# A change to a kernel

A Trainium2 kernel in raw Bass. Each change is traced through the code before it is run; then its result is given, and at the end why.

## The inputs

From the reference program:

~~~python
kernel_name = 'mk_conv_attn_hybrid_d4_conv_nhwc128_r2_65a61b'
~~~

The reference program's inputs, by name, type and shape:

~~~text
x: float32 [2, 32, 32, 64]
L0_conv_w_in: float32 [256, 64]
L0_conv_conv_w: float32 [128, 1, 3, 3]
L0_conv_conv_b: float32 [128]
L0_conv_x_proj_w: float32 [4, 40, 128]
L0_conv_dt_w: float32 [4, 128, 8]
L0_conv_dt_b: float32 [4, 128]
L0_conv_A_logs: float32 [512, 16]
L0_conv_Ds: float32 [512]
L0_conv_ln_w: float32 [128]
L0_conv_ln_b: float32 [128]
L0_conv_w_out: float32 [64, 128]
L1_conv_Wf: float32 [64, 64]
L1_conv_bf: float32 [64]
L1_conv_Wi: float32 [64, 64]
L1_conv_bi: float32 [64]
L1_conv_Wd: float32 [64, 64]
L1_conv_bd: float32 [64]
L1_conv_A_real: float32 [32, 7, 7]
L1_conv_A_imag: float32 [32, 7, 7]
L1_conv_B_real: float32 [32, 7, 7]
L1_conv_B_imag: float32 [32, 7, 7]
L2_attn_w_in: float32 [384, 64]
L2_attn_w_out: float32 [64, 128]
L2_attn_b_out: float32 [64]
L2_attn_ln_w: float32 [64]
L2_ffn_router_w: float32 [64, 8]
L2_ffn_router_b: float32 [8]
L2_ffn_expert_w: float32 [8, 64, 64]
L2_ffn_expert_b: float32 [8, 64]
L3_attn_v_matrix: float32 [4, 8, 1, 64, 64]
L3_attn_q_matrix: float32 [4, 8, 1, 64, 64]
L3_ffn_sigma: float32 [16]
L3_ffn_phi: float32 [2048, 16]
L3_ffn_M_u: float32 [4, 3, 64, 64]
L3_ffn_M_phi_plus: float32 [4, 16, 64, 64]
L3_ffn_M_phi_minus: float32 [4, 16, 64, 64]
L3_ffn_log_weights: float32 [4]
L3_ffn_gumbel: float32 [4]
~~~

## The kernel

This version passes the check below. Parts that the changes do not touch are left out, as marked.

~~~python
from contextlib import ExitStack
import numpy as np
import concourse.bass as bass
from concourse import mybir
F32 = mybir.dt.float32
F32R = mybir.dt.float32r
ALU = mybir.AluOpType
ACT = mybir.ActivationFunctionType
AX = mybir.AxisListType
ADD, SUB, MUL, MAX, MIN = ALU.add, ALU.subtract, ALU.mult, ALU.max, ALU.min
P = 128
B, H, W, C = 2, 32, 32, 64
L = H * W
HALF = L // 2
DI, NS, RANK = 128, 16, 8
DIRS = (1, 2, 3, 0)
ND = len(DIRS)
GROUPS = DI // (P // NS)
# ... lines 19 to 27 left out
E = 8
LAYERS, LH = 4, 8
KF = 16
TAPS = 3
TOE = 2 * HALF + 1
SPANS = ((0, 64), (64, 128), (128, 256), (256, 512))
LOG_RATE_MAX, STEP_MIN = 69.0, 1e-28
# ... lines 35 to 41 stand in the diff
V_CONVB, V_D, V_LNW, V_LNB, V_BF, V_BI, V_BD, NVEC = 0, 1, 5, 6, 7, 9, 11, 13
R_BOUT, R_LNW, R_RB, R_LW, R_GU, NROW = 0, 64, 128, 136, 140, 144
STEPS = {
    "scalar": ("pick_exp", "k_exp", "q_exp", "k_tok_ready", "q_t_ready", "r_exp", "g_t_ready",
              "w_out_ready", "filters_out"),
    "vector": ("x2_ready", "pick_logits", "picked", "k_max", "q_shifted", "q_ready", "ctx_ready",
# ... lines 48 to 52 left out
def wait(engine, sem, value):
    if isinstance(value, int) and value <= 0:
        return
    engine.wait_ge(sem, value)
def program(nc, x_cm, consts, vec, rows, sel_c, w_in, conv_w, w_dt, w_bc, par, w_out, w_gate, ab, dft,
            w_qv, w_k, w_attn, w_router, w_expert, b_expert, v_t, q_t, phi, sigma, m_phi, m_u, out):
    with ExitStack() as ctx:
# ... lines 60 to 62 left out
        def sig(name):
            if name not in sems:
                sems[name] = ctx.enter_context(nc.semaphore(name))
            return sems[name]
# ... lines 67 to 69 left out
        def reach(name):
            engine, value = step_of(name)
            steps_made[engine] += 1
            assert steps_made[engine] == value, name
            return sig(engine + "_steps")
        def after(name):
            engine, value = step_of(name)
            return sig(engine + "_steps"), value
        ps = ctx.enter_context(nc.psum_tensor("ps", [P, 8, HALF], F32))
        def banks(a, n=2):
            return ps[:, a:a + n, :].rearrange("p a n -> p (a n)")
# ... lines 81 to 87 left out
        def con(name):
            return cst[:, CONST[name][0]:CONST[name][1]]
        ident = con("ident")
        sel = sb("sel", [P, 8, P], F32R)
        stack = sb("stack", [P, B, 2, 2, L], F32R)
        red = con("red").rearrange("p (v m) -> p v m", v=4)
        merge = con("merge").rearrange("p (h r m) -> p h r m", h=2, r=2)
        split = con("split").rearrange("p (r m) -> p r m", r=2)
        AREA = 36 * L + KF
        area = sb("area", [P, AREA])
        cut = [0]
        def take(n):
            a = cut[0]
            cut[0] += n
            assert cut[0] <= AREA, cut
            return area[:, a:a + n]
# ... lines 104 to 125 left out
        ab_sb = state[0:2 * KK, 4:6, :].rearrange("p s n -> p (s n)")[:, 9 * DI:9 * DI + P].rearrange(
            "p (f m) -> p f m", f=2)
        dft_sb = state[:, 6:8, :]
        cut[0] = 0
# ... lines 130 to 136 stand in the diff
        tail = cut[0]
        cut[0] = KF * TOE
        qv = take(4 * L).rearrange("p (u n) -> p u n", u=UN)
        q_e = take(2 * L)
        q_t_sb = take(2 * L)
        cut[0] = tail
        k_e = take(2 * L)
        w_qv_sb = take(2 * 256)
        w_k_sb = take(2 * P)
        w_attn_sb = take(C)
# ... lines 147 to 149 left out
        cut[0] = tail
        w_exp_sb = take(2 * 512)
        w_rt_sb = take(2 * E)
        b_exp_sb = take(UN * C)
        prod = take(2 * 512).rearrange("p (a n) -> p a n", a=2)
        gates = take(6 * P)
        cut[0] = tail
        v_sb = take(LAYERS * 512).rearrange("p (l n) -> p l n", l=LAYERS)
        q_sb = take(2 * LH * P).rearrange("p (a h m) -> p a h m", a=2, h=LH)
# ... lines 159 to 167 stand in the diff
        w_ar = take(4 * TAPS * P).rearrange("p (g a m) -> p g a m", g=4, a=TAPS)
        fin = ln_c
        z_gate = sb("z_gate", [P, B, L])
        w_gate_sb = sb("w_gate_sb", [P, 3, 2, 64])
        par_sb = sb("par_sb", [P, ND, 17])
        par_now = sb("par_now", [P, 16])
        bias_now = sb("bias_now", [P, 1])
# ... lines 175 to 180 stand in the diff
            count = [0]
            def link(ins, hold=True):
                count[0] += 1
                ins.then_inc(sem, 1)
                if hold:
                    engine.wait_ge(sem, count[0])
# ... lines 187 to 203 left out
        def ends(k, b):
            return isinstance(k, int) and k == ND - 1 and b == B - 1
        POOL_COLS = 160
        def recurrence(engine, link, cols):
# ... lines 208 to 216 left out
            engine.wait_ge(sig("gates_out"), 3)
# ... lines 218 to 221 left out
            engine.wait_ge(sig("gates_out"), 5)
# ... lines 223 to 243 left out
        def norm_dve(dve, link, n, src, dst):
# ... lines 245 to 250 left out
            dve.tensor_tensor(units(dst), units(ln_c), over(st_rstd, C), MUL).then_inc(sig("normed"), 1)
        def norm_act(act, link, n):
            act.wait_ge(sig("norm_centered"), n)
            act.activation(ln_q, ln_c, ACT.Square).then_inc(sig("norm_squares"), 1)
# ... lines 255 to 260 stand in the diff
            def load(name, dst, src):
                sp.dma_start(dst, src).then_inc(sig(name), 16)
            load("x_in", x_res[:], x_cm)
            load("consts_in", cst[:], consts)
            load("ab_in", ab_sb, ab)
            load("dft_in", dft_sb[0:2 * KK, :, :], dft)
# ... lines 267 to 275 left out
            load("phi_in", phi_sb, phi)
            load("sigma_in", sig_sb[:, 0:1], sigma)
            load("rows_in", rowb[:], rows.broadcast_to([P, NROW]))
            sp.wait_ge(sig("phi_scaled"), 1)
            sp.dma_start(phi_dram.ap(), phi_sb).then_inc(sig("phi_out"), 16)
            def restack(n, b):
                for what, (ready, parts) in enumerate((("delta_split", (ta, te)), ("u_split", (tu, tw)))):
                    wait(sp, sig(ready), n + 1)
                    if what == 0:
                        wait(sp, sig("units_spread"), GROUPS * (n - 1))
                    for part, src in enumerate(parts):
                        for half in range(2):
                            sp.dma_start(stack[64 * part:64 * part + 64, b, what, half, :].bitcast(F32),
                                         src[64 * half:64 * half + 64]).then_inc(sig("stacked"), 16)
# ... lines 290 to 302 stand in the diff
            load("b_exp_in", b_exp_sb, b_expert)
            for i in range(4):
                if i >= 2:
                    sp.wait_ge(sig("m_added"), i - 1)
                sp.dma_start(m_in[:, i % 2], m_phi[:, i]).then_inc(sig(f"m_in_{i % 2}"), 16)
            sp.wait_ge(*after("moe_done"))
            load("v_in", v_sb, v_t)
            for l in range(LAYERS):
                if l >= 2:
                    sp.wait_ge(sig("s_done"), l - 1)
                sp.dma_start(q_sb[:, l % 2], q_t[:, l]).then_inc(sig(f"q_in_{l % 2}"), 16)
            sp.wait_ge(*after("lin_done"))
            for i in range(4):
# ... lines 316 to 330 stand in the diff
            sp.wait_ge(sig("stored"), 32)
        @block.gpsimd
        def _(pool):
# ... lines 334 to 349 left out
            pool.tensor_tensor(ta[:, 0:HALF], ta[:, 0:HALF], ta[:, HALF:L], ADD).then_inc(sig("mag_sq"), 1)
            pool.wait_ge(sig("scale_logs"), 3)
            pool.tensor_tensor(te[:, 0:HALF], te[:, 0:HALF], te[:, HALF:L], ADD).then_inc(sig("scale_sum"), 1)
# ... lines 353 to 356 left out
            for dst, src in ((ai2, spec[:, 1, :]), (bi2, spec[:, 3, :])):
                pool.tensor_scalar(dst[:, 0, :], src, -1.0, None, MUL)
                pool.tensor_copy(dst[:, 1, :], src).then_inc(sig("spec_ready"), 1)
# ... lines 360 to 362 left out
            def low(n):
                wait(pool, sig("delta_high"), n + 1)
                pool.tensor_tensor(high(te), tz, ta, SUB).then_inc(sig("delta_split"), 1)
            def slot(k, s):
# ... lines 367 to 369 left out
                wait(pool, sig("scanned"), GROUPS * n + i + 1)
                pool.tensor_tensor(state[:, i % 8, :], state[:, i % 8, :], c_rep[:, b, :],
                                   MUL).then_inc(sig("weighed"), 1)
                if i == 5 and not ends(k, b):
                    rest(n + 1)
                if i == 7 and not ends(k, b):
                    low(n + 1)
            rest(0)
            low(0)
# ... lines 379 to 396 stand in the diff
                pool.wait_ge(sig("ar_weighted"), i + 1)
                new = w_ar[:, 3 - i].rearrange("p a m -> p (a m)")
                if i == 0:
                    pool.tensor_copy(new, ar_in[:, 0, :]).then_inc(sig("ar_added"), 1)
                else:
# ... lines 402 to 407 stand in the diff
            act.preload_act_table_set("natural_log_exp_and_others")
            act.wait_ge(sig("eps_set"), 1)
            act.wait_ge(sig("spec_done"), 1)
            act.activation(spec[:, 0:2, :], ps[:, 0:2, :], ACT.Copy)
            act.activation(spec[:, 2:4, :], ps[:, 2:4, :], ACT.Copy, scale=0.1).then_inc(sig("spec_out"), 1)
# ... lines 413 to 416 left out
            act.activation(small[:, 5:6], small[:, 4:5], ACT.Exp, scale=-0.5).then_inc(sig("gn_rstd"), 1)
# ... lines 418 to 421 left out
            act.activation(te[:, 0:HALF], mag, ACT.Exp, scale=-1.0).then_inc(sig("scale_logs"), 1)
            act.wait_ge(sig("scale_logs"), 1)
            act.activation(te[:, 0:HALF], te[:, 0:HALF], ACT.Ln, bias=1.0).then_inc(sig("scale_logs"), 1)
            act.activation(te[:, HALF:L], mag, ACT.Ln, bias=eps8[:]).then_inc(sig("scale_logs"), 1)
            act.wait_ge(sig("scale_sum"), 1)
            act.activation(te[:, 0:HALF], te[:, 0:HALF], ACT.Exp, scale=-1.0).then_inc(sig("scale_exp"), 1)
# ... lines 428 to 430 left out
            act.activation(sel[:].rearrange("p v m -> p (v m)"), sel_in, ACT.Copy).then_inc(sig("sel_ready"), 1)
# ... lines 432 to 437 left out
            for b in range(B):
                act.wait_ge(sig("z_done"), b + 1)
                act.activation(z_gate[:, b, :], banks(4 + 2 * b), ACT.Silu).then_inc(sig("z_ready"), 1)
            act.wait_ge(sig("w_dt_done"), 1)
            act.activation(w_all[:, :, 0, :], ps[:, 0, :].rearrange("p (a m) -> p a m", a=ND),
                           ACT.Copy).then_inc(sig("w_dt_ready"), 1)
            act.preload_act_table_set("natural_log_exp_and_others")
            def set_weights(k):
                act.activation(w_now.unsqueeze(1), w_all[:, bass.ds(k, 1), :, :],
                               ACT.Copy).then_inc(sig("w_now_set"), 1)
                act.activation(bias_now[:].unsqueeze(1), par_sb[:, bass.ds(k, 1), 16:17],
                               ACT.Copy).then_inc(sig("bias_set"), 1)
            def set_rates(k):
                wait(act, sig("decayed"), PER * k)
                act.activation(par_now[:].unsqueeze(1), par_sb[:, bass.ds(k, 1), 0:16],
                               ACT.Copy).then_inc(sig("rates_set"), 1)
            def soft(n, k, b, step):
                if step == "z":
# ... lines 456 to 458 left out
                    act.activation(tz, banks(6), ACT.Identity, bias=bias_now[:]).then_inc(sig("tz_ready"), 1)
                    act.activation(ta, banks(6), ACT.Abs, bias=bias_now[:]).then_inc(sig("abs_ready"), 1)
                elif step == "exp":
                    wait(act, sig("abs_ready"), n + 1)
                    act.activation(te, ta, ACT.Exp, scale=-1.0).then_inc(sig("exp_ready"), 1)
# ... lines 464 to 469 left out
                elif step == "rest":
                    wait(act, sig("log_ready"), n + 1)
                    act.activation(tw, tw, ACT.Identity, bias=1.0, scale=-1.0).then_inc(sig("w_rest"), 1)
                elif step == "b":
                    wait(act, sig("projected"), 3 * n + 2)
                    act.activation(b_rep[:, b, :], banks(6), ACT.Copy).then_inc(sig("b_ready"), 1)
                elif step == "delta":
                    wait(act, sig("delta_ready"), n + 1)
                    act.activation(high(ta), tz, ACT.Copy).then_inc(sig("delta_high"), 1)
                elif step == "u":
                    wait(act, sig("u_ready"), n + 1)
                    act.activation(high(tu), tw, ACT.Copy).then_inc(sig("u_high"), 1)
                elif step == "c":
                    wait(act, sig("projected"), 3 * n + 3)
                    act.activation(c_rep[:, b, :], banks(6), ACT.Copy).then_inc(sig("c_ready"), 1)
            soft_at = {2: ["z"], 3: ["exp"], 4: ["one_plus"], 5: ["log"], 6: ["rest", "b"], 8: ["delta"],
                       9: ["u"], 10: ["c"]}
            def slot(k, s):
                n, b, i = split_slot(k, s)
                wait(act, sig("units_spread"), GROUPS * n + i + 1)
                wait(act, sig("scanned"), GROUPS * n + i - 1)
                if s == 0:
                    wait(act, sig("rates_set"), k + 1)
                act.activation(decay[:, i % 2, :], banks(0), ACT.Exp,
                               scale=par_now[:, i:i + 1]).then_inc(sig("decayed"), 1)
# ... lines 495 to 501 stand in the diff
                        act.activation(xs[:, pb, bass.ds(pk, 1), :], banks(4).unsqueeze(1),
                                       ACT.Copy).then_inc(sig("y_free"), 1)
                if s == 12 and not (isinstance(k, int) and k == ND - 1):
                    set_weights(k + 1)
                if s == PER - 1 and not (isinstance(k, int) and k == ND - 1):
# ... lines 507 to 512 left out
            act.sem_inc(sig("y_free"), 1)
# ... lines 514 to 523 left out
            for b in range(B):
                act.wait_ge(sig("y_var"), b + 1)
                link(act.activation(squares[b], banks(4 + 2 * b), ACT.Ln, bias=eps5[:]))
                act.activation(squares[b], squares[b], ACT.Exp, scale=-0.5).then_inc(sig("y_rstd"), 1)
            for b in range(B):
                act.wait_ge(sig("y_normed"), b + 1)
                act.activation(ysum[b], ysum[b], ACT.Identity, bias=vecs[:, V_LNB:V_LNB + 1],
                               scale=vecs[:, V_LNW:V_LNW + 1]).then_inc(sig("y_affine"), 1)
            act.wait_ge(sig("gn_var"), 2)
            link(act.activation(small[:, 4:5], small[:, 3:4], ACT.Ln, bias=eps5[:]))
            act.activation(small[:, 5:6], small[:, 4:5], ACT.Exp, scale=-0.5).then_inc(sig("gn_rstd"), 1)
# ... lines 535 to 544 left out
            act.activation(sp_x, banks(6), ACT.Copy).then_inc(sig("gates_out"), 2)
            act.preload_act_table_set("sigmoid_and_others")
            for g, (dst, col) in enumerate(((sp_f, None), (sp_i, V_BI))):
                act.wait_ge(sig("gates_done"), 3 + g)
                for r in range(2):
                    bias = small[:, 26 + r:27 + r] if col is None else vecs[:, col + r:col + r + 1]
                    ins = act.activation(pairs(dst)[:, r, :], ps[:, 2 * g + r, :], ACT.Sigmoid, bias=bias)
                ins.then_inc(sig("gates_out"), 1)
            act.preload_act_table_set("natural_log_exp_and_others")
            def to_tokens(n, dst, first=2):
                act.wait_ge(sig("turned"), n)
                act.activation(dst, banks(first), ACT.Copy).then_inc(sig("turned_out"), 1)
            to_tokens(1, tok_flat)
            act.wait_ge(*after("pick_logits"))
            act.activation(small[:, 40:44], small[:, 36:40], ACT.Exp, bias=small[:, 45:46]).then_inc(reach("pick_exp"), 1)
# ... lines 560 to 562 left out
            act.activation(k_e, ps[:, 4:8, :].rearrange("p a n -> p (a n)"), ACT.Exp, bias=small[:, 129:130],
                           accum_out=small[:, 130:131]).then_inc(reach("k_exp"), 1)
            for r in range(2):
                act.wait_ge(sig("qv_done"), r + 1)
                act.activation(qv[:, 8 * r:8 * r + 8, :].rearrange("p u n -> p (u n)"),
                               ps[:, 0:4, :].rearrange("p a n -> p (a n)"), ACT.Copy).then_inc(sig("qv_out"), 1)
            act.wait_ge(*after("q_shifted"))
            act.activation(q_e, q_e, ACT.Exp).then_inc(reach("q_exp"), 1)
            act.wait_ge(*after("k_turned"))
            act.activation(k_tok, ps[:, 4:8, :].rearrange("p a n -> p (a n)"), ACT.Copy).then_inc(reach("k_tok_ready"), 1)
            act.wait_ge(*after("q_turned"))
            act.activation(q_t_sb, ps[:, 0:4, :].rearrange("p a n -> p (a n)"), ACT.Copy).then_inc(reach("q_t_ready"), 1)
            norm_act(act, link, 2)
            norm_act(act, link, 3)
            to_tokens(3, xn_t, 0)
            act.wait_ge(*after("r_shifted"))
            act.activation(gates[:, 0:P], gates[:, 0:P], ACT.Exp).then_inc(reach("r_exp"), 1)
# ... lines 580 to 587 stand in the diff
            to_tokens(4, xn_t, 0)
            for l in range(LAYERS):
                act.wait_ge(sig("t_done"), l + 1)
                act.activation(t_sb, ps[:, 3, :], ACT.Copy).then_inc(sig("t_out"), 1)
                act.wait_ge(sig("wt_done"), l + 1)
                act.activation(wt_sb, ps[:, 6, 0:P], ACT.Copy).then_inc(sig("wt_out"), 1)
            act.wait_ge(*after("w_turned"))
            act.activation(wt_sb, ps[:, 6, 0:P], ACT.Copy).then_inc(reach("w_out_ready"), 1)
# ... lines 596 to 598 left out
            for t in range(2):
                act.activation(u_t[:, t, 1:HALF + 1].rearrange("p (q n) -> p q n", q=4),
                               banks(2).rearrange("p (q t n) -> p t q n", q=4, t=2)[:, t, :, ::-1],
                               ACT.Copy).then_inc(sig("u_t_ready"), 1)
            for i in range(4):
# ... lines 604 to 623 stand in the diff
            link = chainer(dve, sig("dve_step"))
            pair_ps = ps[:, 7, 0:2]
            def group_norm(x, n):
                for h in range(2):
                    link(dve.bn_stats(small[:, 8 + 6 * h:14 + 6 * h], x[:, h * HALF:(h + 1) * HALF]))
                dve.bn_aggr(small[:, 0:2], small[:, 8:20]).then_inc(sig("gn_stats"), 1)
# ... lines 630 to 638 left out
            for b in range(B):
                r = slice(64 * b, 64 * b + 64)
                dve.tensor_scalar(pads[b][r, 1:33, 1:33], x_res[r].rearrange("p (h w) -> p h w", h=H),
                                  small[r, 20:21], small[r, 5:6], SUB, MUL).then_inc(sig("gn_out"), 1)
# ... lines 643 to 658 left out
            def finish_soft(n, k, b, step):
# ... lines 660 to 667 left out
                elif step == 2:
                    wait(dve, sig("delta_ready"), n + 1)
                    dve.tensor_tensor(tw.unsqueeze(1), tz.unsqueeze(1),
                                      xs[:, b, bass.ds(k, 1), :], MUL).then_inc(sig("u_ready"), 1)
                elif step == 3:
                    wait(dve, sig("u_high"), n + 1)
                    dve.tensor_tensor(high(tw), tw, tu, SUB).then_inc(sig("u_split"), 1)
            def drive_unit(n, b, i):
                if i == 0:
                    wait(dve, sig("b_ready"), n + 1)
                wait(dve, sig("units_spread"), GROUPS * n + i + 1)
                wait(dve, sig("scanned"), GROUPS * n + i - 3)
                dve.tensor_tensor(drive[:, i % 4, :], banks(2), b_rep[:, b, :], MUL).then_inc(sig("driven"), 1)
            def slot(k, s):
                n, b, i = split_slot(k, s)
                nk, nb = following(k, b)
                if i < GROUPS - 1:
                    drive_unit(n, b, i + 1)
                elif not ends(k, b):
                    drive_unit(n + 1, nb, 0)
                wait(dve, sig("decayed"), GROUPS * n + i + 1)
                wait(dve, sig("driven"), GROUPS * n + i + 1)
# ... lines 690 to 715 left out
            for b in range(B):
                dve.wait_ge(sig("y_mean"), b + 1)
                dve.tensor_tensor(ysum[b], ysum[b], banks(2 * b), SUB).then_inc(sig("y_centered"), 1)
# ... lines 719 to 727 left out
            dve.tensor_scalar(xn1, x_res[:], small[:, 20:21], small[:, 5:6], SUB, MUL).then_inc(sig("gn_out"), 1)
            recurrence(dve, link, slice(0, HALF - POOL_COLS))
            dve.sem_inc(sig("dve_recurred"), 1)
            dve.wait_ge(*after("l1_done"))
            quarters = lambda t: t.rearrange("p (q n t) -> p q n t", q=4, t=2)
            dve.tensor_tensor(quarters(xn_t)[:, :, ::-1, :], quarters(x_res[:]), quarters(banks(0)),
                              ADD).then_inc(reach("x2_ready"), 1)
            logits, peak, probs, hard = small[:, 36:40], small[:, 44:45], small[:, 40:44], small[:, 48:52]
            rank = con("rank")
            link(dve.tensor_tensor(logits, rowb[:, R_LW:R_LW + 4], rowb[:, R_GU:R_GU + 4], ADD))
            link(dve.tensor_reduce(peak, logits, AX.X, MAX))
            dve.tensor_scalar(small[:, 45:46], peak, -1.0, None, MUL).then_inc(reach("pick_logits"), 1)
# ... lines 740 to 742 left out
            link(dve.tensor_scalar(probs, probs, peak, None, MUL))
            link(dve.tensor_reduce(peak, probs, AX.X, MAX))
            link(dve.tensor_scalar(hard, probs, peak, None, ALU.is_equal))
            link(dve.tensor_tensor(hard, hard, rank[:, 4:8], MUL))
# ... lines 747 to 753 stand in the diff
            link(dve.tensor_reduce(small[:, 128:129], ps[:, 4:8, :].rearrange("p a n -> p (a n)"), AX.X, MAX))
            dve.tensor_scalar(small[:, 129:130], small[:, 128:129], -1.0, None, MUL).then_inc(reach("k_max"), 1)
            q_heads = qv[:, :, 0:P].rearrange("p u (h d) -> p u h d", h=HEADS)
            q_st = small[:, 136:200]
            q_rep = q_st.rearrange("p (u h) -> p u h", u=UN).unsqueeze(3).broadcast_to([P, UN, HEADS, DH])
# ... lines 759 to 761 left out
            dve.tensor_tensor(q_sh, q_heads, q_rep, SUB).then_inc(reach("q_shifted"), 1)
# ... lines 763 to 765 left out
            dve.tensor_tensor(q_sh, q_sh, q_rep, MUL).then_inc(reach("q_ready"), 1)
# ... lines 767 to 770 left out
            dve.tensor_tensor(ctx_m, ps[:, 4, 0:P], con("heads"), MUL).then_inc(reach("ctx_ready"), 1)
            dve.wait_ge(*after("mix_done"))
            dve.tensor_scalar(mix_m, ps[:, 5, 0:C], small[:, 131:132], None, MUL).then_inc(reach("mix_ready"), 1)
# ... lines 774 to 778 left out
            dve.wait_ge(sig("normed"), 2)
            link(dve.tensor_tensor(units(xn_t), units(xn_t), row(R_LNW), MUL))
            link(dve.tensor_tensor(tok_flat, tok_flat, xn_t, ADD))
            dve.sem_inc(reach("attn_done"), 1)
# ... lines 783 to 789 left out
            dve.tensor_tensor(lg, lg, over(top, E), SUB).then_inc(reach("r_shifted"), 1)
# ... lines 791 to 804 left out
            dve.tensor_tensor(g2, g2, over(den, E), MUL).then_inc(reach("gates_ready"), 1)
            dve.wait_ge(*after("gates_ready"))
            for u in range(UN):
                dve.wait_ge(sig("expert_done"), u + 1)
                dve.tensor_tensor(prod[:, u % 2, :].rearrange("p (e c) -> p e c", e=E),
                                  ps[:, 4 + u % 4, :].rearrange("p (e c) -> p e c", e=E),
                                  g2[:, u, :].unsqueeze(2).broadcast_to([P, E, C]), MUL).then_inc(sig("weighted"), 1)
                if u >= 1:
                    dve.wait_ge(sig("weighted"), u)
                    dve.tensor_reduce(units(xn)[:, u - 1, :], prod[:, (u - 1) % 2, :].rearrange(
                        "p (e c) -> p c e", e=E), AX.X, ADD).then_inc(sig("expert_sum"), 1)
# ... lines 816 to 822 left out
            dve.sem_inc(reach("moe_done"), 1)
            norm_dve(dve, link, 4, tok_flat, xn)
            dve.memset(is_sb, 0.0).then_inc(reach("is_zero"), 1)
            dve.wait_ge(*after("gram_done"))
            dve.tensor_tensor(g_sb, ps[:, 2, 0:P], con("images"), MUL).then_inc(sig("g_ready"), 1)
            dve.wait_ge(*after("is_zero"))
            for l in range(LAYERS):
                dve.wait_ge(sig("s_done"), l + 1)
                wait(dve, sig("wt_done"), l)
                for b in range(B):
                    r = slice(64 * b, 64 * b + 64)
                    ins = dve.scalar_tensor_tensor(is_sb[r, r], ps[r, 4, 0:C], 1.0 / (L * LH), con("ident")[r, r],
                                                   MUL, ADD)
                ins.then_inc(sig("is_ready"), 1)
# ... lines 837 to 839 left out
                    dve.wait_ge(sig("g_done"), l + 1)
                    dve.tensor_copy(g_sb, ps[:, 7, 0:P]).then_inc(sig("g_ready"), 1)
            dve.wait_ge(*after("lin_out"))
# ... lines 843 to 848 stand in the diff
                                  ps[:, 2 + h, :], ADD).then_inc(sig("out_ready"), 1)
        @block.tensor
        def _(pe):
            def half(ap, h):
                return ap[:, h * HALF:(h + 1) * HALF]
# ... lines 854 to 861 left out
            def pair_mean(n):
                pe.wait_ge(sig("gn_stats"), n)
                pe.matmul(ps[:, 7, 0:2], con("pair"), small[:, 0:2], start=True, stop=True).then_inc(sig("gn_pair"), 1)
# ... lines 865 to 888 left out
            def project(n, k, b, what, h):
                if h == 0:
                    if what == 0:
                        wait(pe, sig("w_now_set"), k + 1)
                        wait(pe, sig("c_ready"), n)
                    else:
                        wait(pe, sig(("abs_ready", "b_ready")[what - 1]), n + 1)
                mm = pe.matmul(ps[:, 6 + h, :].unsqueeze(1), w_now[:, what, :],
                               xs[:, b, bass.ds(k, 1), h * HALF:(h + 1) * HALF], start=True, stop=True)
                if h == 1:
                    mm.then_inc(sig("projected"), 1)
            def spread(n, b, i):
                u = GROUPS * n + i
                if i == 0:
                    wait(pe, sig("stacked"), 128 * (n + 1))
                wait(pe, sig("decayed"), u)
                wait(pe, sig("driven"), u)
                j, v = i % 4, i // 4
                for q in range(4):
                    mm = pe.matmul(ps[:, q, :], sel[:, 4 * (j % 2) + v, :],
                                   stack[:, b, q // 2, j // 2, (q % 2) * HALF:(q % 2 + 1) * HALF],
                                   start=True, stop=True)
                mm.then_inc(sig("units_spread"), 1)
            def sum_states(n, b, v, h, free=None):
                if h == 0:
                    wait(pe, sig("weighed"), GROUPS * n + 4 * v + 4)
                    if v == 0:
                        free()
                for j in range(4):
                    mm = pe.matmul(ps[32 * j:32 * j + 32, 4 + h, :], red[:, v, :],
                                   state[:, (4 * v + j) % 8, h * HALF:(h + 1) * HALF],
                                   start=(v == 0), stop=(v == 3))
                if h == 1:
                    mm.then_inc(sig("summed"), 1)
            def slot(k, s):
                n, b, i = split_slot(k, s)
                spread(n, b, i)
                nk, nb = following(k, b)
                def free():
                    if ends(k, b):
# ... lines 929 to 940 stand in the diff
                    pe.wait_ge(sig("z_ready"), 2)
                for h in range(2):
                    project(0, 0, 0, what, h)
# ... lines 944 to 962 left out
            mm.then_inc(reach("l0_done"), 1)
# ... lines 964 to 978 left out
            mm.then_inc(reach("l1_done"), 1)
# ... lines 980 to 983 left out
            def tile(t):
                return lambda j: t[:, j * P:(j + 1) * P]
            pe.wait_ge(*after("x2_ready"))
            turn(lambda j: xn_t.rearrange("p (q n t) -> p q t n", q=4, t=2)[:, j // 2, j % 2, :], 2)
            pe.wait_ge(sig("normed"), 1)
            turn(tile(xn), 0)
            pe.wait_ge(sig("turned_out"), 2)
            pe.wait_ge(sig("w_k_in"), 16)
# ... lines 992 to 995 left out
            mm.then_inc(reach("k_done"), 1)
# ... lines 997 to 1025 left out
            mm.then_inc(reach("attn_out"), 1)
            pe.wait_ge(sig("normed"), 3)
# ... lines 1028 to 1032 left out
            mm.then_inc(reach("router_done"), 1)
            pe.wait_ge(sig("w_exp_in"), 16)
            for u in range(UN):
                if u == 4:
                    pe.wait_ge(*after("gates_ready"))
                    pe.transpose(ps[:, 3, 0:P], gates[:, P:2 * P], ident).then_inc(reach("g_turned"), 1)
# ... lines 1039 to 1046 left out
            mm.then_inc(reach("bias_done"), 1)
            pe.wait_ge(sig("normed"), 4)
            for j in range(TILES):
                mm = pe.matmul(ps[:, 2, 0:P], tile(xn)(j), tile(xn)(j), start=(j == 0), stop=(j == TILES - 1))
            mm.then_inc(reach("gram_done"), 1)
# ... lines 1052 to 1071 left out
            pe.transpose(ps[:, 6, 0:P], wt_sb, ident).then_inc(reach("w_turned"), 1)
            pe.wait_ge(*after("w_out_ready"))
            pe.wait_ge(sig("turned_out"), 4)
            for j in range(TILES):
                mm = pe.matmul(ps[:, j // 4, (j % 4) * P:(j % 4 + 1) * P], tile(xn_t)(j), wt_sb, start=True, stop=True)
            mm.then_inc(reach("lin_out"), 1)
# ... lines 1078 to 1123 stand in the diff
                lo, hi = SPANS[g]
                bank, at = lo // 256, lo % 256
                out_v = ps[:, bank, :].rearrange("p (t n) -> p t n", t=2)[:, :, at:at + hi - lo]
                for a, dst, src in ((0, out_v, u_t[:, :, 1 + lo:1 + hi]), (2, out_v, u_t[:, :, lo:hi]),
                                    (1, out_v[:, 0, :], u_t[:, 1, lo:hi]), (1, out_v[:, 1, :], u_t[:, 0, 1 + lo:1 + hi])):
                    mm = pe.matmul(dst, w_ar[:, g, a, :], src, start=False, stop=(g % 2 == 0 and a == 1),
# ... lines 1130 to 1136 stand in the diff
                    mm = pe.transpose(ps[:, 2 + j // 4, (j % 4) * P:(j % 4 + 1) * P], flat[:, q // 2, t, q % 2, :], ident)
                if q % 2 == 1:
                    mm.then_inc(sig("out_turned"), 1)
def constants():
    c = np.zeros((P, NCONST), np.float32)
    def part(name):
        return c[:, CONST[name][0]:CONST[name][1]]
    p = np.arange(P)
    part("ident")[:] = np.eye(P)
    for v in range(4):
        part("red")[:, v * 32:(v + 1) * 32] = (p[:, None] // NS + 8 * v) == np.arange(32)[None, :]
    sel = np.stack([(p[:, None] % 64 - 8 * v) == p[None, :] // NS for v in range(8)], 1).astype(np.float32)
    part("pair")[:] = 0.5 * (p[:, None] // 2 == p[None, :] // 2)
    part("mean")[:] = 1.0 / P
# ... lines 1151 to 1156 stand in the diff
        for h in range(2):
            at = part("merge")[64 * h:64 * h + 64, (2 * h + r) * P:(2 * h + r + 1) * P]
            at[:] = (q // 32 * 64 + r * 32 + q % 32)[:, None] == p[None, :]
    k, t = np.arange(KK), np.arange(L)
    at = (12 + k[:, None] // 7) * (t[None, :] // W) + (12 + k[:, None] % 7) * (t[None, :] % W)
# ... lines 1162 to 1164 left out
def layouts(i):
# ... lines 1166 to 1173 left out
    consts, sel, dft = constants()
# ... lines 1175 to 1235 left out
~~~

## The check

Each version is built for the chip and then run in the instruction-level simulator with its race detector on. The run must end, and the outputs must be finite and agree with the reference within bounds. A version can fail by a data race, a semaphore race, a deadlock, NaN or inf, wrong values, a read of memory that it has not written, or a refusal by the build. The simulator fills memory that was never written with NaN and refuses most reads of bytes that still belong to an earlier tile. The race detector takes semaphore waits and drains, with what follows from them, as order. Queue order serves between TensorE's matmuls and transposes, except in the row-tile case below; on another engine it does not order a compute instruction's write after an earlier compute instruction's read, whatever the distance. It also counts as data races, when nothing orders them, two engines on one PSUM bank and 32-partition quadrant, reads included; two matmuls from different row tiles of one tiling mode into one bank and quadrant; and two Pool instructions in which different Q7 cores both read or both write the same 16 partitions, the cores being counted from each operand's start partition. A wait on an engine's compute instruction covers its earlier compute instructions. Most reads of SBUF or PSUM bytes last written under another tensor's name are refused, padding included.

## Change 1, to the kernel above

~~~diff
--- before.py
+++ after.py
@@ -35,7 +35,7 @@
 _o = 0
 CONST = {}
 for _name, _n in (("ident", P), ("red", 4 * 32), ("pair", P), ("mean", P),
-                  ("heads", P), ("images", P), ("split", P), ("merge", 4 * P), ("rank", E)):
+                  ("heads", P), ("images", P), ("split", P), ("merge", 4 * P), ("rank", E), ("sign", 1)):
     CONST[_name] = (_o, _o + _n)
     _o += _n
 NCONST = _o
@@ -130,7 +130,8 @@
         xn1, sp_f, sp_i, sp_r, sp_a, sp_x, sp_d, sp_o, sp_v, sp_m, sp_n, sp_s = (take(L) for _ in range(12))
         cut[0] = 0
         toep = take(KF * TOE).rearrange("p (k n) -> p k n", k=KF)
-        w_seg = take(KF * 512).rearrange("p (k s g e) -> p k s g e", k=KF, s=2, g=4)
+        w_seg = take(KF * 256).rearrange("p (k n) -> p k n", k=KF)
+        filt = take(4 * L).rearrange("p (a b n) -> p a b n", a=2, b=B)
         later = cut[0]
         m_in = take(4 * L).rearrange("p (i s n) -> p i s n", i=2, s=2)
         ln_c, ln_q, xn, xn_t = take(L), take(L), take(L), take(L)
@@ -159,9 +160,8 @@
         t_sb = ln_q[:, 0:512]
         g_sb, is_sb, u_sb, wt_sb = (ln_q[:, 512 + P * a:512 + P * (a + 1)] for a in range(4))
         cut[0] = later
-        w_work = take(2 * 8 * P).rearrange("p (a g b e) -> p a g b e", a=2, g=8, b=B)
-        eo = take(2 * L).rearrange("p (s t n) -> p s t n", s=2, t=2)
-        assert cut[0] <= later + 4 * L
+        w_work = take(2 * 256).rearrange("p (a n) -> p a n", a=2)
+        y_back = take(L)
         cut[0] = tail
         u_t = take(2 * (HALF + 1)).rearrange("p (t n) -> p t n", t=2)
         ar_in = take(2 * TAPS * P).rearrange("p (i n) -> p i n", i=2)
@@ -175,6 +175,9 @@
         w_out_sb = sb("w_out_sb", [P, C])
         small = sb("small", [P, 256])
         phi_sb = tok[0:2 * KF, 0:5, :].rearrange("p j n -> p (j n)")
+        spare = stack[:].rearrange("p b w h n -> p (b w h n)")
+        xn_hl = spare[:, 0:2 * L].rearrange("p (s n) -> p s n", s=2)
+        toep_hl = spare[:, 2 * L:2 * L + 4 * TOE].rearrange("p (a s n) -> p a s n", a=2, s=2)
         sig_sb = sb("sig_sb", [2 * KF, 4])
         phi_dram = nc.dram_tensor("phi_scaled", [2 * KF, 640], F32)
         def chainer(engine, sem):
@@ -255,6 +258,27 @@
             act.wait_ge(sig("norm_var"), n)
             link(act.activation(st_rstd, st_var, ACT.Ln, bias=eps5[:], scale=1.0 / C))
             act.activation(st_rstd, st_rstd, ACT.Exp, scale=-0.5).then_inc(sig("norm_rstd"), 1)
+        def filtered(engine, k, a, s):
+            wait(engine, sig("convolved"), 2 * k + s + 1)
+            if s == 0 and (not isinstance(k, int) or k >= 2):
+                engine.wait_ge(sig("mixed"), k - 1)
+            b = 0 if engine is nc.scalar else 1
+            dst, src = filt[64 * s:64 * s + 64, a, b, :], banks(2 + 2 * s)[64 * b:64 * b + 64]
+            if b == 0:
+                engine.activation(dst, src, ACT.Copy).then_inc(sig("filtered_0"), 1)
+            else:
+                engine.tensor_copy(dst, src).then_inc(sig("filtered_1"), 1)
+        def filter_loop(engine, split_rows):
+            def pair_of(k0, more):
+                for a in range(2):
+                    for s in range(2):
+                        filtered(engine, k0 + a, a, s)
+                    if more:
+                        split_rows(k0 + 2 + a, a)
+            pair_of(0, True)
+            with engine.Fori(1, KF // 2 - 1) as pair:
+                pair_of(2 * pair, True)
+            pair_of(KF - 2, False)
         block = ctx.enter_context(nc.Block())
         @block.sync
         def _(sp):
@@ -290,13 +314,13 @@
             for n in range(B * ND):
                 restack(n, n % B)
             sp.wait_ge(*after("x2_ready"))
+            load("w_qv_in", w_qv_sb, w_qv)
+            load("w_k_in", w_k_sb, w_k)
+            load("w_attn_in", w_attn_sb, w_attn)
             sp.wait_ge(sig("phi_out"), 16)
             for odd, cols in ((0, HALF), (1, HALF + 1)):
                 src = bass.AP(phi_dram, 640 * odd + 1 - odd, [[1, P], [2 * 640, KF], [1, cols]])
                 sp.dma_start(toep[:, :, odd * HALF:odd * HALF + cols], src).then_inc(sig("toep_in"), 16)
-            load("w_qv_in", w_qv_sb, w_qv)
-            load("w_k_in", w_k_sb, w_k)
-            load("w_attn_in", w_attn_sb, w_attn)
             sp.wait_ge(*after("attn_done"))
             load("w_exp_in", w_exp_sb, w_expert)
             load("w_rt_in", w_rt_sb, w_router)
@@ -316,15 +340,6 @@
                 if i >= 2:
                     sp.wait_ge(sig("ar_added"), i - 1)
                 sp.dma_start(ar_in[:, i % 2], m_u[:, i]).then_inc(sig(f"ar_in_{i % 2}"), 16)
-            sp.wait_ge(sig("w_work_zero"), 1)
-            def mixing(k, a):
-                for b in range(B):
-                    r = slice(64 * b, 64 * b + 64)
-                    sp.dma_start(w_work[r, a, :, b, :],
-                                 w_seg[r, k].rearrange("p s g e -> p (s g) e")).then_inc(sig(f"w_work_in_{a}"), 16)
-            for k in range(KF):
-                wait(sp, sig("mixed"), 2 * (k - 1))
-                mixing(k, k % 2)
             for h in range(2):
                 sp.wait_ge(sig("out_ready"), h + 1)
                 sp.dma_start(out[:, h * HALF:(h + 1) * HALF], fin[:, h * HALF:(h + 1) * HALF]).then_inc(sig("stored"), 16)
@@ -379,18 +394,17 @@
             scan_loop(pool, slot)
             recurrence(pool, link, slice(HALF - POOL_COLS, HALF))
             pool.sem_inc(sig("pool_recurred"), 1)
+            def of_span(g):
+                return w_seg.rearrange("p k (g e) -> p k g e", g=4)[:, :, g, :]
             pool.wait_ge(*after("attn_done"))
             for i in range(4):
                 plus, minus = (m_in[:, i % 2, s].rearrange("p (k e) -> p k e", k=KF) for s in range(2))
-                pool.wait_ge(sig("m_weighted"), i + 1)
-                for s, op in enumerate((ADD, SUB)):
-                    link(pool.tensor_tensor(w_seg[:, :, s, 3 - i, :], plus, minus, op), s == 1)
-                for s in range(2) if i else ():
-                    link(pool.tensor_tensor(w_seg[:, :, s, 3 - i, :], w_seg[:, :, s, 3 - i, :],
-                                            w_seg[:, :, s, 4 - i, :], ADD), s == 1)
-                pool.sem_inc(sig("m_added"), 1)
-            pool.memset(w_work[:, 0], 0.0)
-            pool.memset(w_work[:, 1], 0.0).then_inc(sig("w_work_zero"), 1)
+                pool.wait_ge(sig("m_weighted"), 2 * (i + 1))
+                ins = pool.tensor_tensor(of_span(3 - i), plus, minus, ADD)
+                if i:
+                    link(ins)
+                    ins = pool.tensor_tensor(of_span(3 - i), of_span(3 - i), of_span(4 - i), ADD)
+                ins.then_inc(sig("m_added"), 1)
             pool.wait_ge(*after("lin_done"))
             pool.memset(u_t[:, :, 0:1], 0.0).then_inc(sig("u_t_zero"), 1)
             for i in range(4):
@@ -402,6 +416,16 @@
                     pool.wait_ge(sig("ar_added"), i)
                     pool.tensor_tensor(new, w_ar[:, 4 - i].rearrange("p a m -> p (a m)"), ar_in[:, i % 2, :],
                                        ADD).then_inc(sig("ar_added"), 1)
+            def weights(k, a):
+                if not isinstance(k, int) or k >= 2:
+                    pool.wait_ge(sig("mixed"), k - 1)
+                pool.tensor_copy(w_work[:, a:a + 1, :], w_seg[:, bass.ds(k, 1), :]).then_inc(sig("w_work_set"), 1)
+            pool.wait_ge(sig("m_added"), 4)
+            for a in range(2):
+                weights(a, a)
+            with pool.Fori(1, KF // 2) as pair:
+                for a in range(2):
+                    weights(2 * pair + a, a)
         @block.scalar
         def _(act):
             link = chainer(act, sig("act_step"))
@@ -495,7 +519,7 @@
                 nk, nb = following(k, b)
                 for step in soft_at.get(i, []) if not ends(k, b) else []:
                     soft(n + 1, nk, nb, step)
-                if i == 4:
+                if i == 5:
                     pk, pb = (k - 1, 1) if b == 0 else (k, 0)
                     if not isinstance(pk, int) or 0 <= pk < ND - 1:
                         wait(act, sig("summed"), 4 * n)
@@ -580,8 +604,10 @@
             for i in range(4):
                 act.wait_ge(sig(f"m_in_{i % 2}"), 16 * (i // 2 + 1))
                 act.wait_ge(*after("picked"))
-                act.activation(m_in[:, i % 2], m_in[:, i % 2], ACT.Copy,
-                               scale=small[:, 56 + i:57 + i]).then_inc(sig("m_weighted"), 1)
+                for s in range(2):
+                    at = 56 + 4 * s + i
+                    act.activation(m_in[:, i % 2, s], m_in[:, i % 2, s], ACT.Copy,
+                                   scale=small[:, at:at + 1]).then_inc(sig("m_weighted"), 1)
             act.wait_ge(*after("g_turned"))
             act.activation(gates[:, 5 * P:6 * P], ps[:, 3, 0:P], ACT.Copy).then_inc(reach("g_t_ready"), 1)
             norm_act(act, link, 4)
@@ -604,20 +630,19 @@
                 act.wait_ge(sig(f"ar_in_{i % 2}"), 16 * (i // 2 + 1))
                 act.activation(ar_in[:, i % 2], ar_in[:, i % 2], ACT.Copy,
                                scale=small[:, 56 + i:57 + i]).then_inc(sig("ar_weighted"), 1)
-            def filtered(h, s):
-                wait(act, sig("convolved"), h + 1)
-                if not isinstance(h, int) or h >= 2:
-                    wait(act, sig("mixed"), h - 1)
-                act.activation(eo[:, s].rearrange("p t n -> p (t n)"), banks(2 + 2 * s),
-                               ACT.Copy).then_inc(sig("filtered"), 1)
-            filtered(0, 0)
-            filtered(1, 1)
-            with act.Fori(1, KF) as k:
-                filtered(2 * k, 0)
-                filtered(2 * k + 1, 1)
-            act.wait_ge(sig("mixed"), 2 * KF)
+            def toep_high(k, a):
+                if not isinstance(k, int) or k >= 2:
+                    act.wait_ge(sig("convolved"), 2 * k - 2)
+                act.activation(toep_hl[:, a, 0:1, :], toep[:, bass.ds(k, 1), :], ACT.Copy).then_inc(sig("toep_high"), 1)
+            act.wait_ge(sig("normed"), 5)
+            act.activation(xn_hl[:, 0, :], xn, ACT.Copy).then_inc(sig("xn_high"), 1)
+            act.wait_ge(sig("toep_in"), 32)
+            for a in range(2):
+                toep_high(a, a)
+            filter_loop(act, toep_high)
+            act.wait_ge(sig("mixed"), KF)
             act.wait_ge(*after("ar_done"))
-            act.activation(eo[:, 0].rearrange("p t (g n) -> p (t g) n", g=4)[:, :, ::-1],
+            act.activation(y_back.rearrange("p (t g n) -> p (t g) n", t=4, g=2)[:, :, ::-1],
                            banks(0).rearrange("p (g n) -> p g n", n=P), ACT.Copy).then_inc(reach("filters_out"), 1)
         @block.vector
         def _(dve):
@@ -747,7 +772,8 @@
             link(dve.tensor_reduce(peak, hard, AX.X, MAX))
             link(dve.tensor_scalar(hard, hard, peak, None, ALU.is_equal))
             link(dve.tensor_tensor(hard, hard, probs, SUB))
-            dve.tensor_tensor(small[:, 56:60], hard, probs, ADD).then_inc(reach("picked"), 1)
+            link(dve.tensor_tensor(small[:, 56:60], hard, probs, ADD))
+            dve.tensor_scalar(small[:, 60:64], small[:, 56:60], con("sign"), None, MUL).then_inc(reach("picked"), 1)
             dve.wait_ge(sig("turned_out"), 1)
             norm_dve(dve, link, 1, tok_flat, xn)
             dve.wait_ge(*after("k_done"))
@@ -843,6 +869,15 @@
             link(dve.tensor_tensor(tok_flat, tok_flat, banks(0), ADD))
             dve.sem_inc(reach("lin_done"), 1)
             norm_dve(dve, link, 5, tok_flat, xn)
+            dve.wait_ge(sig("xn_high"), 1)
+            dve.tensor_tensor(xn_hl[:, 1, :], xn, xn_hl[:, 0, :].bitcast(F32), SUB).then_inc(sig("xn_low"), 1)
+            def toep_low(k, a):
+                dve.wait_ge(sig("toep_high"), k + 1)
+                dve.tensor_tensor(toep_hl[:, a, 1:2, :], toep[:, bass.ds(k, 1), :],
+                                  toep_hl[:, a, 0:1, :].bitcast(F32), SUB).then_inc(sig("toep_low"), 1)
+            for a in range(2):
+                toep_low(a, a)
+            filter_loop(dve, toep_low)
             for h in range(2):
                 dve.wait_ge(sig("out_turned"), h + 1)
                 dve.tensor_tensor(fin[:, h * HALF:(h + 1) * HALF], tok_flat[:, h * HALF:(h + 1) * HALF],
@@ -929,12 +964,14 @@
                         pe.wait_ge(sig("y_last"), 1)
                     else:
                         wait(pe, sig("y_free"), n + 1)
-                if i in (0, 1, 4, 5, 8, 9) and not ends(k, b):
-                    project(n + 1, nk, nb, i // 4, i % 4)
-                elif i in (2, 3) and not (isinstance(k, int) and s < GROUPS and k == 0):
-                    sum_states(n - 1, 1 - b, 3, i - 2)
-                elif i in (6, 7, 10, 11, 14, 15):
-                    sum_states(n, b, (i - 6) // 4, (i - 6) % 4, free)
+                if i in (1, 2, 5, 6, 9, 10) and not ends(k, b):
+                    project(n + 1, nk, nb, i // 4, (i - 1) % 4)
+                elif i in (3, 4) and not (isinstance(k, int) and s < GROUPS and k == 0):
+                    sum_states(n - 1, 1 - b, 3, i - 3)
+                elif i in (7, 8, 11, 12, 15):
+                    sum_states(n, b, (i - 7) // 4, (i - 7) % 4, free)
+                elif i == 0 and not (isinstance(k, int) and s < GROUPS and k == 0):
+                    sum_states(n - 1, 1 - b, 2, 1)
             for what in range(3):
                 if what == 0:
                     pe.wait_ge(sig("orders_ready"), 1)
@@ -1078,46 +1115,48 @@
             pe.wait_ge(sig("normed"), 5)
             turn(tile(xn), 2)
             pe.wait_ge(sig("u_t_ready"), 2)
-            pe.wait_ge(sig("toep_in"), 32)
-            def convolve(k, s):
-                h = 2 * k + s
-                if not isinstance(h, int) or h >= 2:
-                    wait(pe, sig("filtered"), h - 1)
+            pe.wait_ge(sig("xn_low"), 1)
+            def convolve(k, a, s):
+                if s == 0:
+                    pe.wait_ge(sig("toep_low"), k + 1)
+                if not isinstance(k, int) or k >= 1:
+                    for b in range(B):
+                        pe.wait_ge(sig(f"filtered_{b}"), 2 * k + s - 1)
                 for t in range(2):
                     for q in range(4):
-                        n = HALF - P * q
-                        first = 0 if s == 0 else HALF + t
-                        mm = pe.matmul(ps[:, 2 + 2 * s + t, P * q:HALF].unsqueeze(1), tile(xn)(2 * q + (t ^ s)),
-                                       toep[:, bass.ds(k, 1), first:first + n], start=(q == 0), stop=(q == 3))
+                        n, first, j = HALF - P * q, (0 if s == 0 else HALF + t), 2 * q + (t ^ s)
+                        for i, (x_part, row_part) in enumerate(((0, 0), (0, 1), (1, 0))):
+                            mm = pe.matmul(ps[:, 2 + 2 * s + t, P * q:HALF], xn_hl[:, x_part, j * P:(j + 1) * P],
+                                           toep_hl[:, a, row_part, first:first + n],
+                                           start=(q + i == 0), stop=(q == 3 and i == 2))
                 mm.then_inc(sig("convolved"), 1)
-            def mix(pair, a, s, first=False):
-                wait(pe, sig("filtered"), 4 * pair + 2 * a + s + 1)
-                if s == 0:
-                    wait(pe, sig(f"w_work_in_{a}"), 32 * (pair + 1))
+            def mix(k, a, first=False):
+                pe.wait_ge(sig("w_work_set"), k + 1)
+                for b in range(B):
+                    pe.wait_ge(sig(f"filtered_{b}"), 2 * k + 2)
                 for g in (3, 2, 1, 0):
                     lo, hi = SPANS[g]
-                    bank = lo // 256
-                    mm = pe.matmul(ps[:, bank, :].rearrange("p (t n) -> p t n", t=2)[:, :, lo % 256:lo % 256 + hi - lo],
-                                   w_work[:, a, 4 * s + g].rearrange("p b e -> p (b e)"), eo[:, s, :, lo:hi],
-                                   start=first and g >= 2, stop=False, skip_group_check=True)
+                    for b in range(B):
+                        mm = pe.matmul(
+                            ps[64 * b:64 * b + 64, lo // 256, :].rearrange(
+                                "p (t n) -> p t n", t=2)[:, :, lo % 256:lo % 256 + hi - lo],
+                            w_work[:, a, g * C:(g + 1) * C],
+                            filt[:, a, b, :].rearrange("p (t n) -> p t n", t=2)[:, :, lo:hi],
+                            start=first and g >= 2, stop=False, skip_group_check=True)
                 mm.then_inc(sig("mixed"), 1)
-            convolve(0, 0)
-            convolve(0, 1)
-            mix(0, 0, 0, True)
-            convolve(1, 0)
-            mix(0, 0, 1)
-            convolve(1, 1)
-            mix(0, 1, 0)
-            with pe.Fori(1, KF // 2) as p:
-                convolve(2 * p, 0)
-                mix(p - 1, 1, 1)
-                convolve(2 * p, 1)
-                mix(p, 0, 0)
-                convolve(2 * p + 1, 0)
-                mix(p, 0, 1)
-                convolve(2 * p + 1, 1)
-                mix(p, 1, 0)
-            mix(KF // 2 - 1, 1, 1)
+            convolve(0, 0, 0)
+            convolve(0, 0, 1)
+            convolve(1, 1, 0)
+            mix(0, 0, True)
+            convolve(1, 1, 1)
+            with pe.Fori(1, KF // 2) as pair:
+                convolve(2 * pair, 0, 0)
+                mix(2 * pair - 1, 1)
+                convolve(2 * pair, 0, 1)
+                convolve(2 * pair + 1, 1, 0)
+                mix(2 * pair, 0)
+                convolve(2 * pair + 1, 1, 1)
+            mix(KF - 1, 1)
             pe.wait_ge(sig("ar_added"), 4)
             pe.wait_ge(sig("u_t_zero"), 1)
             for g in (3, 2, 1, 0):
@@ -1130,7 +1169,7 @@
                                    skip_group_check=True)
             mm.then_inc(reach("ar_done"), 1)
             pe.wait_ge(*after("filters_out"))
-            flat = eo[:, 0].rearrange("p t n -> p (t n)").rearrange("p (h t q n) -> p h t q n", h=2, t=2, q=2)
+            flat = y_back.rearrange("p (h t q n) -> p h t q n", h=2, t=2, q=2)
             for q in range(4):
                 for t in range(2):
                     j = 2 * q + t
@@ -1151,6 +1190,7 @@
     part("heads")[:] = p[:, None] // DH == p[None, :] // DH
     part("images")[:] = p[:, None] // C == p[None, :] // C
     part("rank")[:] = np.arange(E, 0, -1)
+    part("sign")[:, 0] = np.where(p < C, 1, -1)
     q = np.arange(64)
     for r in range(2):
         part("split")[:, r * 64:(r + 1) * 64] = p[:, None] == (q // 32 * 64 + r * 32 + q % 32)[None, :]
~~~

### Trace

1. Inventory, in diff order.
 - `CONST` gains `sign`, one column, filled at the end of the diff.
 - `w_seg` shrinks from 16*512 to 16*256 columns. `filt` takes the freed 4096.
 - `w_work` (512 columns) and `y_back` (1024) replace the old `w_work` and `eo` at `later`.
 - `spare`, `xn_hl` and `toep_hl` are F32R views of `stack`.
 - `filtered` and `filter_loop` now serve ACT and DVE, with `filtered_0` and `filtered_1`.
 - SP: three weight loads move ahead of the `phi_out` wait, and the `mixing` DMAs go.
 - Pool: `of_span`, `m_weighted` at 2(i+1), and `weights` with `w_work_set`.
 - ACT: the `y_free` copy moves from i == 4 to 5. It also gets per-s scaling, `xn_high`, `toep_high` and `y_back`.
 - DVE: `small[:, 60:64]`, `xn_low`, `toep_low`, `filter_loop`.
 - PE: the slot schedule in the scan shifts by one, `convolve` uses three F32R products, and `mix` writes 64-partition halves.

2. Space. Old `w_seg` is 8192 columns; new `w_seg` plus `filt` is 4096+4096 = 8192, so `later` does not move. `w_work` plus `y_back` is 1536, inside `m_in`'s 4096. `spare` holds 8L = 8192, and the views need 2048+4*1025 = 6148. All fit.

3. Do the moved loads of `w_qv_sb`, `w_k_sb` and `w_attn_sb` hit `phi_sb`, which the `phi_out` DMA reads? `phi_sb` lies in `tok`, whose allocation is not printed. If `tok` is the store behind `tok_flat`, as the names suggest, it is live throughout the attention, so the loads could not share bytes with it in the passing kernel. No sign of a fault, though the deciding line is unseen.

4. Pool `w_seg`. At i=0 one add writes span 3. At i=1 the add into span 2 is linked; that wait also covers the earlier span 3 write, then span 3 is read. `m_weighted` receives 2 per i, so `2 * (i + 1)` is right. Row half 1 sees `minus` times -1, which replaces the SUB. `sign` is written in `constants()`, and the tensor_scalar reading `small[:, 56:60]` follows a `link`. Sound.

5. `w_work` reuses `m_in` bytes after `wait_ge(sig("m_added"), 4)`. `weights(k)` waits `mixed` at k-1; for k=2 that is 1, meaning mix(0) has finished reading slot 0. Sound at k=15 too (14, mix(13)).

6. Filter pipeline. `toep_high(2)` waits `convolved` 2, so both halves of k=0 are done. convolve(1,1,0) waits `filtered_b` at 1, which is (0,0), for banks 2 and 3. filtered(2, s=0) waits `convolved` 5 and `mixed` 1. mix(15) waits `filtered_b` at 32 = 2*16. ACT reads partitions 0-63 and DVE 64-127, so a bank × quadrant is never shared by the two readers. The Trainium skill's PSUM page says different quadrants of one bank may be accessed together.

7. `mix` start flags. g=3 starts bank 1 and g=2 starts bank 0 for each b. The zero region is the bank on the quadrants written, as the Trainium skill's PSUM page states, so b=1's start leaves b=0's bits alone. g=1 and g=0 then overwrite on cleared bits. Contraction over 128 rows sums both s. Sound.

8. PE scan schedule. Project: i=1,2 give what 0, h 0,1; i=5,6 what 1; i=9,10 what 2. ACT "z" at i=2, "b" at 6 and "c" at 10 wait `projected`, and PE reaches those h=1 matmuls in the same slot, after the spread. No cycle.

9. Sums, old: i=6,7 → v=0; 10,11 → v=1; 14,15 → v=2 h=0 and h=1, all inside image n. Then 2,3 of the next image → v=3. New: 7,8 → v=0; 11,12 → v=1; 15 → (15-7)=8, v=2 h=0 only. v=2 h=1 moves to i == 0 of the next image through `sum_states(n - 1, 1 - b, 2, 1)`, and v=3 goes to i=3,4.

10. Middle trip, n=1: slot 0 gives v=2 h=1 of n=0 and `summed` 3. Slots 3,4 give `summed` 4. ACT at i=5 waits `summed` 4n = 4, then raises `y_free` before PE's free at i=7. The h=1 call has no wait of its own, and h=0 waited for `weighed` earlier on the same engine. The middle is sound.

11. Last trip, n = B*ND-1 = 7: slot 15 issues v=2 h=0. Who issues v=2 h=1 of n=7? The new branch would need a slot i=0 of n=8. In the old code only v=3 of the last image remained after the loop, so its tail (lines 944 to 962, left out) must have issued v=3 h=0,1. Does the diff alter that tail? Hunk headers settle it: the hunk -929,12 +964,14 ends with an offset of 37, and the next is -1078 +1115, again offset 37. No line between changed. The old tail could not already hold v=2 h=1, since that sum would have been accumulated twice.

12. Consequence. `if h == 1: mm.then_inc(sig("summed"), 1)` fires 4 times per image: 8*4 = 32 in the old kernel, with the last image's v=3 making the 32nd. In the new kernel one h=1 call is missing, so `summed` stops at 31. Whatever reads the last image's sums in banks 4 and 5 must have waited for the 32nd increment if it uses this semaphore. That wait is in omitted DVE lines (690 to 715). With 31 it never passes, `y_last` or the later means never follow, and every engine behind them stops. If the reader instead ordered on another PE signal, bank 5 would lack units 8 to 11 of the last image, giving wrong values.

13. Is the queue before that point clean? The DVE scan reuse of state slots during n=7 needs at most the sums of n=6 and the early ones of n=7 (v=0, v=1), all issued. The run therefore reaches the end of the scan before it fails, and the new filter stage is never entered.

14. Weighing: the filter rewrite holds in the printed lines. The missing v=2 h=1 of the last image is certain on every schedule. The forecast is a hang on `summed` after the scan, with wrong values as the lesser possibility because the final wait is not printed.

Verdict before the run: it deadlocks (chance of passing: 5 in 100).

### Result

The version deadlocked.

~~~text
DeadlockException: Deadlock detected!
simulate(): machine quiescent with 73 timeline(s) still parked — deadlock:
  core 0 I-1086: parked on SemWait { wait: SyncWait { sync_type: semaphore, id: 197, ant_name: Some("y_centered"), wait_mode: sem_ge_imm, wait_value: Some(1), wait_reg: None }, receive_overhead_ns: 8 }
  core 0 I-157: parked on SemWait { wait: SyncWait { sync_type: semaphore, id: 122, ant_name: Some("vector_steps"), wait_mode: sem_ge_imm, wait_value: Some(1), wait_reg: None }, receive_overhead_ns: 0 }
  core 0 I-1986: parked on SemWait { wait: SyncWait { sync_type: semaphore, id: 196, ant_name: Some("summed"), wait_mode: sem_ge_imm, wait_value: Some(32), wait_reg: None }, receive_overhead_ns: 7 }
[cut]
~~~

## Trying a fix

Steps 11 and 12 found it. The message's I-1986 waits for `summed` at 32, the increment those steps count as missing; I-1086, parked on `y_centered` at 1, and I-157, on `vector_steps` at 1, are likely behind it.

~~~diff
--- before.py
+++ after.py
@@ -971,4 +971,6 @@
                 elif i in (7, 8, 11, 12, 15):
                     sum_states(n, b, (i - 7) // 4, (i - 7) % 4, free)
+                    if i == 15 and ends(k, b):
+                        sum_states(n, b, 2, 1)
                 elif i == 0 and not (isinstance(k, int) and s < GROUPS and k == 0):
                     sum_states(n - 1, 1 - b, 2, 1)
~~~

In the last image, slot 15 now issues both halves of v=2 before the tail's v=3, so `summed` reaches 32 and bank 5 gets units 8 to 11. The second half needs no wait beyond the first's `weighed`. Other images keep their schedule. The remaining risk is the filter stage, which never ran: its printed counts and space agree, but F32R rounding, left-out uses of `small[:, 60:64]` and races there are untested. Chance of passing: 82 in 100.

The patched version passed the check.

The pass confirms that the missing v=2, h=1 half of the last image was the fault: with it the scan ends and the filter stage runs within bounds and without a reported race. The patch cures it, adds no wait and keeps the shifted schedule for all other images; only the last image gives up the spacing of that half. The tail after the loop could issue it too, but is not printed. The patched version was not run on a chip.

## Why change 1 failed

The rule is one of counting: a wait for at least a value passes only if the increments that the program issues add up to that value, and in `sum_states` each is of 1 and comes from a call with h=1. The old list `(6, 7, 10, 11, 14, 15)` protected this by issuing both halves of v=2 inside the same image, so that no more than v=3 was left over. A chip would hang too: the Trainium skill's page on debugging hangs lists unsatisfiable semaphore waits as a cause.

The trace in hindsight. Step 11 decided it: no slot follows image 7, and the equal hunk offsets show the tail untouched. The first result settles step 12's doubt whether the last reader waits on `summed`, and so rules out its alternative of silent wrong values. Of the two followers that step 12 offers, "`y_last` or the later means", PE's wait for `y_last` at 1 cannot hang on the 32nd increment: in the last image `free()` makes PE wait for `y_last` at 1 before it issues v=0, so that increment comes before the last image's sums.

Step 3 rested on the unprinted `tok` allocation and step 13 on left-out slot-reuse waits; steps 11 and 12 inferred the unprinted tail and final wait. The pass of the patched version bears out steps 11 and 12. It also exercises the filter rewrite of steps 5 to 7 and the shifted slots of steps 8 to 10, which the patch leaves as the change wrote them, and no fault showed there.

To carry over. When a software-pipelined schedule shifts so that part of an image's work moves into the next image's slots, check that the last image, or the code after it, issues the moved part too, and recount the final semaphore total against its last wait.
